# A change to a kernel

A Trainium2 kernel in raw Bass. Each change is traced through the code before it is run; then its result is given, and at the end why.

## The inputs

From the reference program:

~~~python
kernel_name = 'mk_decoder_postln_d1_seqx_r8_bb0b5a'
~~~

The reference program's inputs, by name, type and shape:

~~~text
x: float32 [16, 128, 128]
ctx_1024: float32 [16, 128, 128]
L0_attn_Wq: float32 [128, 128]
L0_attn_bq: float32 [128]
L0_attn_Wk: float32 [128, 128]
L0_attn_bk: float32 [128]
L0_attn_Wv: float32 [128, 128]
L0_attn_bv: float32 [128]
L0_attn_Wo: float32 [128, 128]
L0_attn_bo: float32 [128]
L0_attn_Weq: float32 [128, 128]
L0_attn_beq: float32 [128]
L0_attn_Wek: float32 [128, 128]
L0_attn_bek: float32 [128]
L0_attn_amp_w: float32 [16, 128]
L0_attn_amp_b: float32 [16]
L0_attn_ph_w: float32 [16, 128]
L0_attn_ph_b: float32 [16]
L0_attn_mix_w: float32 [16, 8, 8]
L0_attn_mix_b: float32 [16, 8]
L0_attn_ln_g: float32 [128]
L0_attn_ln_b: float32 [128]
L0_xattn_Wq: float32 [128, 128]
L0_xattn_bq: float32 [128]
L0_xattn_Wk: float32 [128, 128]
L0_xattn_bk: float32 [128]
L0_xattn_Wv: float32 [128, 128]
L0_xattn_bv: float32 [128]
L0_xattn_Wo: float32 [128, 128]
L0_xattn_bo: float32 [128]
L0_ffn_gate_w: float32 [16, 128]
L0_ffn_w1: float32 [16, 128, 64]
L0_ffn_w3: float32 [16, 128, 64]
L0_ffn_w2: float32 [16, 64, 128]
~~~

## The kernel

This version passes the check below. Parts that the changes do not touch are left out, as marked.

~~~python
import math
from contextlib import ExitStack
import concourse.bass as bass
from concourse import mybir
F32 = mybir.dt.float32
BF16 = mybir.dt.bfloat16
U8 = mybir.dt.uint8
ACT = mybir.ActivationFunctionType
ALU = mybir.AluOpType
AX = mybir.AxisListType
NB = 16
S = 128
D = 128
H = 16
HD = D // H
NE = 16
INTER = 64
TOPK = 4
EPS = 1e-5
SCALE = 1.0 / math.sqrt(HD)
ENT = 0.5
DECAY = 0.1
SUP = 0.3
GH = 4
NG = H // GH
Q_PART = (0, 0, 0, 1, 1, 2)
K_PART = (0, 1, 2, 0, 1, 0)
NP = len(Q_PART)
R1 = NP * 2 * HD
R2 = NP * HD
KC = NE * INTER // 128
TC = 512
NCH = NB * S // TC
WQ, WEQ, WK, WEK, WV, WO, XQ, XK, XV, XO = range(10)
VSZ = 2 * D + 2 * H
class Batch:
    def __init__(self, pair, par):
        self.pair, self.par = pair, par
        self.n = pair * 2 + par
    def back(self, lag):
        p = self.par - lag
        return Batch(self.pair + p // 2, p % 2)
    @property
    def live(self):
        return not isinstance(self.n, int) or 0 <= self.n < NB
def unit_back(b, g, lag):
    q = g - lag
    return b.back(-(q // NG)), q % NG
def build(nc, a, k, out):
    with ExitStack() as ctx:
        def sb(name, shape, dt=F32):
            return ctx.enter_context(nc.sbuf_tensor(name, shape, dt))
        def sem(name):
            return ctx.enter_context(nc.semaphore(name))
# ... lines 55 to 73 left out
        wo_t = sb("wo_t", [128, D])
# ... lines 75 to 104 left out
        stk = [sb(f"stk{p}", [128, 2, H, 2, S], BF16) for p in range(2)]
        stk2 = [stk[p][:].rearrange("p a h u t -> p a (h u t)")[:, :, 0:H * S].rearrange("p a (h t) -> p a h t", t=S)
                for p in range(2)]
        scr1 = [nc.dram_tensor(f"parts1_{p}", (2, 3, 2, 128, 2, S), BF16, kind="Internal").ap() for p in range(2)]
        scr2 = [nc.dram_tensor(f"parts2_{p}", (2, 3, 128, S), BF16, kind="Internal").ap() for p in range(2)]
        vmix = [sb(f"vmix{p}", [128, H, 2, HD]) for p in range(2)]
        mixa = sb("mixa", [128, D])
        mixb = sb("mixb", [128, D])
# ... lines 113 to 143 left out
        bank = [ctx.enter_context(nc.psum_tensor(f"bank{i}", [128, 512], F32)) for i in range(8)]
# ... lines 145 to 162 left out
        class Layer:
            def __init__(self, n, kinds, rows, spills):
# ... lines 165 to 172 left out
                self.rest = sem(f"rest{n}")
                self.mid = sem(f"mid{n}")
                self.low = sem(f"low{n}")
                self.spilled = sem(f"spilled{n}")
                self.stacked = [sem(f"stacked{n}{p}") for p in range(2)]
                self.scores = sem(f"scores{n}")
                self.picked = sem(f"picked{n}")
# ... lines 180 to 196 left out
        L1, L2 = Layer(1, slice(0, 3), R1, 3), Layer(2, slice(0, 1), R2, 1)
        rezeroed = sem("rezeroed")
        TAIL1, TAIL2 = 10, 5
# ... lines 200 to 220 left out
        FT = 10
        PE_QK, PE_BIAS, PE_W, PE_MIX, PE_SUP, PE_C, PE_VSZ = 1, 2, 5, 6, 10, 10, 14
        PE_V2 = PE_VSZ + NB
        PE_X = (3, 7, 8, 9)
        DV_STK0, DV_BIAS, DV_QK, DV_COLS, DV_MIX, DV_SUP, DV_WALL = 2, 5, 9, 13, 14, 27, 31
        DV_END = DV_WALL + NB + 6
        X_BANK, C_BANK, V_BANK = (4, 5, 7, 4), (5, 7, 4, 5), (7, 4, 5, 7)
# ... lines 228 to 230 left out
        def _(sp):
            sp.dma_start(ident[:], k["ident"]).then_inc(in_const, 16)
            def load_x(c, done):
                sp.dma_start(x_tok[:, 4 * c:4 * c + 4, :],
                             a["x"][4 * c:4 * c + 4].rearrange("b t d -> t b d")).then_inc(done, 16)
# ... lines 236 to 243 left out
            for c in range(4):
                sp.dma_start(c_tok[:, 4 * c:4 * c + 4, :],
                             a["ctx_1024"][4 * c:4 * c + 4].rearrange("b t d -> t b d")).then_inc(in_c, 16)
            sp.dma_start(sel_f[:], k["sel"].rearrange("p (c m) -> p c m", c=KC)).then_inc(in_ffn, 16)
            sp.dma_start(w1[:].rearrange("p (e i) -> p e i", e=NE),
                         a["L0_ffn_w1"].rearrange("e h i -> h e i")).then_inc(in_ffn, 16)
            sp.dma_start(w3[:].rearrange("p (e i) -> p e i", e=NE),
                         a["L0_ffn_w3"].rearrange("e h i -> h e i")).then_inc(in_ffn, 16)
            sp.dma_start(w2[:], a["L0_ffn_w2"].rearrange("(c e) i h -> (e i) c h", e=2)).then_inc(in_ffn, 16)
            def spill(L, b):
                sp.wait_ge(L.low, b.n + 1)
                plain = parts[b.par][:, :, :, 0, :].rearrange("p a c t -> p (a c) t")
                if L is L1:
                    to = scr1[b.par].rearrange("a c k p u t -> k p (a c) u t")
                    for tri in range(2):
                        sp.dma_start(to[0, :, :, tri, :], plain).then_inc(L.spilled, 16)
                    sp.dma_start(to[1], parts[b.par][:, :, :, 1:3, :].rearrange("p a c u t -> p (a c) u t")
                                 ).then_inc(L.spilled, 16)
                else:
                    sp.dma_start(scr2[b.par].rearrange("a c p t -> p (a c) t"), plain).then_inc(L.spilled, 16)
            def stack(L, b):
                sp.wait_ge(L.spilled, (b.n + 1) * L.spill_step)
                if not isinstance(b.n, int) or b.n >= 2:
                    sp.wait_ge(L.scores, NG * b.n - NG)
                if L is L1:
                    src = scr1[b.par].rearrange("a c k (f h) u t -> a c (k f) (h u t)", h=H)
                    dst = stk[b.par][:].rearrange("p a h u t -> p a (h u t)")
                else:
                    src = scr2[b.par].rearrange("a c (f h) t -> a c f (h t)", h=H)
                    dst = stk2[b.par].rearrange("p a h t -> p a (h t)")
                n = L.rows // NP
                for at, reps in ((0, 3), (3, 2), (5, 1)):
                    part = Q_PART[at]
                    sp.dma_start(dst[at * n:(at + reps) * n, 0, :],
                                 src[0, part].unsqueeze(0).broadcast_to([reps, n, src.shape[3]])
                                 ).then_inc(L.stacked[b.par], 16)
                    sp.dma_start(dst[at * n:(at + reps) * n, 1, :], src[1, 0:reps]
                                 ).then_inc(L.stacked[b.par], 16)
            def attention(L):
                def pair(p):
                    for par in range(2):
                        spill(L, Batch(p, par))
                        if L is L2 and isinstance(p, int):
                            sp.wait_ge(rezeroed, par + 1)
                        stack(L, Batch(p, par))
                pair(0)
                with sp.Fori(1, NB // 2) as p:
                    pair(p)
            sp.wait_ge(dve_set, DV_STK0)
            attention(L1)
            attention(L2)
            with sp.Fori(0, NCH) as c:
                sp.wait_ge(ftail, c * FT + FT)
                sp.dma_start(out[bass.ds(c * 4, 4)].rearrange("b t d -> t b d"), fout[:]).then_inc(stored, 16)
            sp.wait_ge(stored, 16 * NCH)
        @block.gpsimd
        def _(pool):
            def rows(dst, src):
                n = src.shape[0]
                pool.dma_start(dst, src.unsqueeze(0).broadcast_to([128, n])).then_inc(in_rows, 16)
            for r, n in enumerate(("L0_attn_bq", "L0_attn_beq", "L0_attn_bk", "L0_attn_bek", "L0_xattn_bq",
                                   "L0_xattn_bk", "L0_attn_bv")):
# ... lines 306 to 316 left out
            for p in range(2):
                pool.memset(vmix[p][:, :, 1, :], 1.0)
            def remainder(L, b):
                pool.wait_ge(L.high, b.n + 1)
                if not isinstance(b.n, int) or b.n >= 1:
                    pool.wait_ge(L.low, b.n)
                pool.tensor_tensor(rest[:, :, L.kinds, :], pf[:, :, L.kinds, :], parts[b.par][:, :, 0, L.kinds, :],
                                   ALU.subtract).then_inc(L.rest, 1)
            def lowest(L, b):
                pool.wait_ge(L.mid, b.n + 1)
                if not isinstance(b.n, int) or b.n >= 2:
                    pool.wait_ge(L.stacked[b.par], b.pair * L.stack_step)
                with nc.allow_low_precision(reason="the third of three parts"):
                    pool.tensor_tensor(parts[b.par][:, :, 2, L.kinds, :], rest[:, :, L.kinds, :],
                                       parts[b.par][:, :, 1, L.kinds, :], ALU.subtract).then_inc(L.low, 1)
            def mix_values(b):
                if isinstance(b.n, int) and b.n == 0:
                    pool.wait_ge(gate_step, 12)
                if not isinstance(b.n, int) or b.n >= 2:
                    pool.wait_ge(L1.pv, NG * b.n - NG)
                row = vsz[:, bass.ds(b.n, 1), :].rearrange("p b n -> p (b n)")
                val = row[:, 0:D]
                sup = row[:, D:2 * D].rearrange("p (h f) -> p h f", f=HD)
                c1 = coef[:, 0, bass.ds(b.n, 1), :].rearrange("p b h -> p (b h)").unsqueeze(2)
                c2 = coef[:, 1, bass.ds(b.n, 1), :].rearrange("p b h -> p (b h)").unsqueeze(2)
                ma = mixa[:].rearrange("p (h f) -> p h f", f=HD)
                mb = mixb[:].rearrange("p (h f) -> p h f", f=HD)
                pool.tensor_tensor(ma, sup, c1.broadcast_to([128, H, HD]), ALU.mult).then_inc(L1.v_step, 1)
                pool.tensor_tensor(mb[:, :, 1:HD], sup[:, :, 0:HD - 1], c2.broadcast_to([128, H, HD - 1]),
                                   ALU.mult).then_inc(L1.v_step, 1)
                pool.tensor_tensor(mb[:, :, 0:1], sup[:, :, HD - 1:HD], c2, ALU.mult).then_inc(L1.v_step, 1)
                pool.wait_ge(L1.v_step, b.n * 4 + 3)
                pool.tensor_tensor(mixc[:], mixa[:], mixb[:], ALU.add).then_inc(L1.v_step, 1)
                pool.wait_ge(L1.v_step, b.n * 4 + 4)
                pool.tensor_tensor(vmix[b.par][:, :, 0, :], mixc[:].rearrange("p (h f) -> p h f", f=HD),
                                   val.rearrange("p (h f) -> p h f", f=HD), ALU.add).then_inc(L1.v_ready, 1)
            def power(L, b, which, step, per, steps):
                pool.wait_ge(L.tail, b.n * steps + step)
                pool.tensor_tensor(rstd[:, which:which + 1], veps[:, which:which + 1], minus_half[:, 0:1],
                                   ALU.pow).then_inc(L.rstd, 1)
            def pair1(p):
                for par in range(2):
                    b = Batch(p, par)
                    ahead = b.back(-2)
                    if ahead.live:
                        remainder(L1, ahead)
                    if b.back(3).live:
                        power(L1, b.back(3), 0, 4, 2, TAIL1)
                    if ahead.live:
                        lowest(L1, ahead)
                    if b.back(3).live:
                        power(L1, b.back(3), 1, 9, 2, TAIL1)
                    if b.live:
                        mix_values(b)
            pair1(-1)
            pool.wait_ge(in_rows, 9 * 16)
            pool.wait_ge(in_x0, 16)
            pool.wait_ge(in_x, 3 * 16)
# ... lines 375 to 377 left out
                               ALU.add).then_inc(pool_set, 1)
            pair1(0)
            pair1(1)
            with pool.Fori(2, 7) as p:
                pair1(p)
            pair1(7)
            def residual_bias(lo, hi):
                pool.wait_ge(L1.tail, hi * TAIL1)
                pool.tensor_tensor(xb_all[:, lo:hi, :], x1[:, lo:hi, :],
                                   bo2[:].unsqueeze(1).broadcast_to([128, hi - lo, D]), ALU.add).then_inc(xb2, 1)
# ... lines 388 to 391 left out
            pair1(8)
            remainder(L2, Batch(0, 1))
            lowest(L2, Batch(0, 1))
            residual_bias(8, 12)
            pair1(9)
            residual_bias(12, NB)
            def values2(b):
                if isinstance(b.n, int) and b.n < 2:
                    pool.wait_ge(L1.pv, NG * NB)
                else:
                    pool.wait_ge(L2.pv, NG * b.n - NG)
                pool.tensor_copy(vmix[b.par][:, :, 0, :],
                                 v2_all[:, bass.ds(b.n, 1), :].rearrange("p b (h f) -> p (b h) f", f=HD)
                                 ).then_inc(L2.v_ready, 1)
            def pair2(p):
                for par in range(2):
                    b = Batch(p, par)
                    ahead = b.back(-2)
                    if ahead.live:
                        remainder(L2, ahead)
                        lowest(L2, ahead)
                    if b.back(1).live:
                        values2(b.back(1))
                    if b.back(3).live:
                        power(L2, b.back(3), 0, 4, 1, TAIL2)
            pair2(0)
            pair2(1)
            with pool.Fori(2, 7) as p:
                pair2(p)
            pair2(7)
            pair2(8)
            pair2(9)
            with pool.Fori(0, NCH) as c:
# ... lines 425 to 427 left out
        def _(pe):
            def project(L, b, decayed):
                if not isinstance(b.n, int) or b.n >= 1:
                    pe.wait_ge(L.proj_ev, b.n * 2)
                    if decayed:
                        pe.wait_ge(L.ent_ev, b.n * 2)
                xt = x_t[:, bass.ds(b.n * S, S)]
                if decayed:
                    for side in range(2):
                        for ent in range(2):
                            m = pe.matmul(bank[6][:, 256 * side + 128 * ent:256 * side + 128 * ent + 128],
                                          wqk1[:, side, ent, :, :].rearrange("p f h -> p (f h)"),
                                          xt, start=True, stop=True)
                else:
                    pe.matmul(bank[6][:, 0:128], xw_t[:, 0, :], xt, start=True, stop=True)
                    m = pe.matmul(bank[6][:, 128:256], xw_t[:, 1, :], c_t[:, bass.ds(b.n * S, S)],
                                  start=True, stop=True)
                m.then_inc(L.proj_done, 1)
            def score(L, b, g, decayed):
                u = b.n * NG + g
                if g == 0:
                    pe.wait_ge(L.stacked[b.par], b.pair * L.stack_step + L.stack_step)
                if not isinstance(u, int) or u >= 2:
                    pe.wait_ge(L.exped, u - 1)
                ops = stk[b.par][:, :, :, 0, :] if decayed else stk2[b.par]
                for j in range(GH):
                    m = pe.matmul(bank[g % 2][:, 128 * j:128 * j + 128], ops[:, 0, GH * g + j, :],
                                  ops[:, 1, GH * g + j, :], start=(j == 0), stop=True,
                                  skip_group_check=True)
                if decayed:
                    if not isinstance(u, int) or u >= 1:
                        pe.wait_ge(L.picked, u)
                    for j in range(GH):
                        m = pe.matmul(bank[2][:, 128 * j:128 * j + 128], stk[b.par][:, 0, GH * g + j, 1, :],
                                      stk[b.par][:, 1, GH * g + j, 1, :], start=True, stop=True)
                m.then_inc(L.scores, 1)
            def subtract_max(L, b, g):
                u = b.n * NG + g
                pe.wait_ge(L.maxed, u + 1)
                pe.matmul(bank[g % 2][:].rearrange("p (h t) -> p h t", h=GH), neg_ident[:],
                          shift[:, g % 2, :].unsqueeze(2).broadcast_to([128, GH, S]),
                          start=False, stop=True, skip_group_check=True).then_inc(L.shifted, 1)
            def turn(L, b, g):
                u = b.n * NG + g
                pe.wait_ge(L.exped, u + 1)
                if not isinstance(u, int) or u >= 1:
                    pe.wait_ge(L.turned_ev, u)
                for j in range(GH):
                    t = pe.transpose(bank[3][:, 128 * j:128 * j + 128], prob[g % 2][:, j, :], ident[:])
                t.then_inc(L.turned, 1)
# ... lines 478 to 489 left out
            def to_tokens(L, b, steps, read):
                pe.wait_ge(L.pv_ev, b.n + 1)
                if not isinstance(b.n, int) or b.n >= 1:
                    pe.wait_ge(L.tail, b.n * steps - steps + read)
                for g in range(NG):
                    t = pe.transpose(bank[7][:, 128 * g:128 * g + 128], pvs[:, g, :], ident[:])
                t.then_inc(L.o_tok, 1)
            def turn_out(L, b):
                pe.wait_ge(L.normed, b.n + 1)
                pe.transpose(bank[7][:, 0:128], attn_o[:], ident[:]).then_inc(L.o_t, 1)
            def out_product(L, b, w):
                pe.wait_ge(L.o_t_ev, b.n + 1)
                pe.matmul(bank[7][:, 128:256], attn_ot[:], w, start=True, stop=True).then_inc(L.o_out, 1)
            def pair(L, p, decayed, w, steps):
                for par in range(2):
                    bb = Batch(p, par)
                    for g in range(NG):
                        if g == 0 and bb.back(-2).live:
                            project(L, bb.back(-2), decayed)
                        b = bb.back(1)
                        if b.live:
                            score(L, b, g, decayed)
                        for lag, stage in ((1, subtract_max), (2, turn), (3, weigh)):
                            ub, ug = unit_back(b, g, lag)
                            if ub.live:
                                stage(L, ub, ug)
                        if g == 3 and bb.back(2).live:
                            to_tokens(L, bb.back(2), steps, 1)
                        if g == 0 and bb.back(3).live:
                            turn_out(L, bb.back(3))
                        if g == 1 and bb.back(3).live:
                            out_product(L, bb.back(3), w)
            def attention(L, decayed, w, steps, after_first, before_last, before_end):
                pair(L, 0, decayed, w, steps)
                after_first()
                pair(L, 1, decayed, w, steps)
                with pe.Fori(2, 7) as p:
                    pair(L, p, decayed, w, steps)
                pair(L, 7, decayed, w, steps)
                before_last()
                pair(L, 8, decayed, w, steps)
                before_end()
                pair(L, 9, decayed, w, steps)
# ... lines 533 to 540 left out
            def turn_x(c):
                for j in range(4):
                    t = pe.transpose(bank[X_BANK[c]][:, 128 * j:128 * j + 128], x_tok[:, 4 * c + j, :], ident[:])
                t.then_inc(pe_set, 1)
# ... lines 545 to 560 left out
            pe.wait_ge(in_x, 3 * 16)
            for c in range(1, 4):
                turn_x(c)
            pe.wait_ge(dve_set, DV_SUP)
            pe.matmul(bank[0][:, 0:128], wn[:, WV, :], mix_bd[:], start=True, stop=True)
            pe.matmul(bank[0][:, 128:256], bv_cols[:], mix_bd[:], start=True, stop=True).then_inc(pe_set, 1)
            pe.wait_ge(in_c, 4 * 16)
            for c in range(4):
# ... lines 569 to 590 left out
            pe.wait_ge(act_set, 8)
            def turn_chunk(x, c, to, done):
                for j in range(4):
                    t = pe.transpose(bank[to][:, 128 * j:128 * j + 128], x[:, 4 * c + j, :], ident[:])
                t.then_inc(done, 1)
            def turn_x1():
                pe.wait_ge(L1.proj_ev, 2 * NB)
                pe.wait_ge(L1.ent_ev, 2 * NB)
                for c in range(3):
                    pe.wait_ge(L1.tail, (4 * c + 4) * TAIL1)
                    if c >= 1:
                        pe.wait_ge(turn1_ev, c)
                    turn_chunk(x1, c, 6, turn1)
                pe.wait_ge(turn1_ev, 3)
                project(L2, Batch(0, 0), False)
            def turn_last_x1():
                pe.wait_ge(L1.tail, NB * TAIL1)
                pe.wait_ge(L1.picked, NG * NB)
                turn_chunk(x1, 3, 2, turn1)
            def logits(lo, hi, to):
                for b in range(lo, hi):
                    m = pe.matmul(bank[to][:, NE * (b - lo):NE * (b - lo) + NE], x_t[:, 128 * b:128 * b + 128],
                                  gate_t[:], start=True, stop=True)
                m.then_inc(route_mm, 1)
            def turn_shares(c, to):
                for j in range(4):
                    t = pe.transpose(bank[to][0:48, 64 * j:64 * j + 64].bitcast(BF16),
                                     s3[:, 4 * c + j, :, :].rearrange("p a e -> p (a e)"), ident_bf[:])
                t.then_inc(route_t, 1)
            def route_first():
                pe.wait_ge(L2.proj_ev, 2 * NB)
                pe.wait_ge(L2.tail, 8 * TAIL2)
                turn_chunk(x2, 0, 6, turn2)
                pe.wait_ge(turn1_ev, 4)
                turn_chunk(x2, 1, 2, turn2)
                pe.wait_ge(turn2_ev, 2)
                logits(0, NB // 2, 2)
            def shares_first():
                pe.wait_ge(route, RT_S3)
                turn_shares(0, 6)
                turn_shares(1, 2)
            def nothing():
                pass
            attention(L1, True, wo_t[:], TAIL1, nothing, turn_x1, lambda: project(L2, Batch(0, 1), False))
            attention(L2, False, xw_t[:, 3, :], TAIL2, turn_last_x1, route_first, shares_first)
            pe.wait_ge(L2.exped, NG * NB)
            pe.wait_ge(L2.turned_ev, NG * NB)
            pe.wait_ge(L2.pv_ev, NB)
            pe.wait_ge(route_ev, 2)
            pe.wait_ge(in_ffn, 4 * 16)
# ... lines 641 to 666 left out
            def chunk(c):
                for kk in range(KC):
                    up(c, kk)
                    if kk >= 1:
                        down_product(c, kk - 1)
                    elif not isinstance(c, int) or c >= 1:
                        down_product(c - 1, KC - 1)
# ... lines 674 to 690 left out
        def _(act):
# ... lines 692 to 697 left out
            def take_projection(L, b, decayed):
                act.wait_ge(L.proj_done, b.n + 1)
                if not isinstance(b.n, int) or b.n >= 1:
                    act.wait_ge(L.rest, b.n)
                layer = 0 if decayed else 1
                at = 256 if decayed else 128
                act.activation(pf[:, 0, 0, :], bank[6][:, 0:128], ACT.Identity, bias=bias_q[:, layer:layer + 1],
                               scale=SCALE).then_inc(L.proj_ev, 1)
                col = 2 if decayed else 5
                act.activation(pf[:, 1, 0, :], bank[6][:, at:at + 128], ACT.Identity,
                               bias=bias_t[:, col:col + 1]).then_inc(L.proj_ev, 1)
            def high(L, b, decayed):
                act.wait_ge(L.proj_ev, b.n * 2 + 2)
                if decayed:
                    act.wait_ge(L.ent_ev, b.n * 2 + 2)
                if not isinstance(b.n, int) or b.n >= 2:
                    act.wait_ge(L.spilled, b.n * L.spill_step - L.spill_step)
                act.copy(parts[b.par][:, :, 0, L.kinds, :], pf[:, :, L.kinds, :]).then_inc(L.high, 1)
            def middle(L, b):
                act.wait_ge(L.rest, b.n + 1)
                act.copy(parts[b.par][:, :, 1, L.kinds, :], rest[:, :, L.kinds, :]).then_inc(L.mid, 1)
            def exponent(L, b, g):
                u = b.n * NG + g
                act.wait_ge(L.shifted, u + 1)
                if not isinstance(u, int) or u >= 2:
                    act.wait_ge(L.turned, u - 1)
                act.activation(prob[g % 2][:].rearrange("p h t -> p (h t)"), bank[g % 2][:], ACT.Exp
                               ).then_inc(L.exped, 1)
            def take_turned(L, b, g):
                u = b.n * NG + g
                act.wait_ge(L.turned, u + 1)
                if not isinstance(u, int) or u >= 2:
                    act.wait_ge(L.pv, u - 1)
                act.copy(prob_t[g % 2][:].rearrange("p h t -> p (h t)"), bank[3][:]).then_inc(L.turned_ev, 1)
            def take_pv(L, b):
                act.wait_ge(L.pv, b.n * NG + NG)
                if not isinstance(b.n, int) or b.n >= 1:
                    act.wait_ge(L.o_tok, b.n)
                act.copy(pvs[:].rearrange("p g t -> p (g t)"), bank[4 + b.par][:]).then_inc(L.pv_ev, 1)
            def take_out(L, b):
                act.wait_ge(L.o_t, b.n + 1)
                if not isinstance(b.n, int) or b.n >= 1:
                    act.wait_ge(L.o_out, b.n)
                act.copy(attn_ot[:], bank[7][:, 0:128]).then_inc(L.o_t_ev, 1)
            def pair(L, p, decayed):
                for par in range(2):
                    bb = Batch(p, par)
                    for g in range(NG):
                        ahead = bb.back(-2)
                        if g == 0 and ahead.live:
                            take_projection(L, ahead, decayed)
                            if not decayed:
                                high(L, ahead, decayed)
                        if g == 2 and ahead.live and not decayed:
                            middle(L, ahead)
                        b = bb.back(1)
                        for lag, stage in ((1, exponent), (2, take_turned)):
                            ub, ug = unit_back(b, g, lag)
                            if ub.live:
                                stage(L, ub, ug)
                        if g == 1 and ahead.live and decayed:
                            high(L, ahead, decayed)
                        if g == 2 and bb.back(2).live:
                            take_pv(L, bb.back(2))
                        if g == 3 and ahead.live and decayed:
                            middle(L, ahead)
                        if L is L2 and isinstance(p, int) and (p, par, g) == (8, 0, 0):
                            route_exponent(0, NB // 2, 2)
                        if g == 0 and bb.back(3).live:
                            take_out(L, bb.back(3))
            def attention(L, decayed, after_first, before_last, before_end):
                pair(L, 0, decayed)
                after_first()
                pair(L, 1, decayed)
                with act.Fori(2, 7) as p:
                    pair(L, p, decayed)
                pair(L, 7, decayed)
                before_last()
                pair(L, 8, decayed)
                before_end()
                pair(L, 9, decayed)
            def take_x(c):
                act.wait_ge(pe_set, PE_X[c])
                act.copy(x_t[:, 512 * c:512 * c + 512], bank[X_BANK[c]][:]).then_inc(act_set, 1)
# ... lines 782 to 786 left out
                take_x(1 + par)
                middle(L1, Batch(0, par))
            take_x(3)
            for c in range(4):
                act.wait_ge(pe_set, PE_C + c + 1)
                act.copy(c_t[:, 512 * c:512 * c + 512], bank[C_BANK[c]][:]).then_inc(act_set, 1)
            act.wait_ge(dve_set, DV_WALL + NB)
# ... lines 794 to 801 left out
            def take_chunk(c, frm, made, done):
                act.wait_ge(made, c + 1)
                act.copy(x_t[:, 512 * c:512 * c + 512], bank[frm][:]).then_inc(done, 1)
            def first_parts2(par):
                take_projection(L2, Batch(0, par), False)
                high(L2, Batch(0, par), False)
                middle(L2, Batch(0, par))
            def take_x1():
                for c in range(3):
                    take_chunk(c, 6, turn1, turn1_ev)
                act.wait_ge(L1.rest, NB)
                act.wait_ge(L1.spilled, NB * L1.spill_step)
                first_parts2(0)
            def take_shares(c, frm):
                act.wait_ge(route_t, c + 1)
                act.copy(st[0:48, 512 * c:512 * c + 512], bank[frm][0:48, 0:256].bitcast(BF16)
                         ).then_inc(route_ev, 1)
            def take_x2():
                take_chunk(0, 6, turn2, turn2_ev)
                take_chunk(1, 2, turn2, turn2_ev)
            def route_exponent(lo, hi, steps):
                act.wait_ge(route, steps)
                act.activation(rt[:, 1, lo:hi, :], rt[:, 0, lo:hi, :], ACT.Exp).then_inc(route_exp, 1)
            def route_between():
                take_shares(0, 6)
                take_shares(1, 2)
            def nothing():
                pass
            attention(L1, True, nothing, take_x1, lambda: first_parts2(1))
            attention(L2, False, lambda: take_chunk(3, 2, turn1, turn1_ev), take_x2, route_between)
            def gate(c, kk):
                u = c * KC + kk
                act.wait_ge(gate_mm, u + 1)
                if not isinstance(u, int) or u >= 2:
                    act.wait_ge(glu, u - 1)
                act.activation(sg[kk % 2], bank[kk % 2][:], ACT.Silu).then_inc(silu, 1)
# ... lines 838 to 851 left out
        def _(dve):
            made = [0]
            def step(ins):
                made[0] += 1
                ins.then_inc(dve_set, 1)
                return made[0]
            def after(n):
                dve.wait_ge(dve_set, n)
            def carry():
                dve.memset(waiter[:, 0:1], 0.0)
            def entangled(b):
                dve.wait_ge(L1.proj_ev, b.n * 2 + 2)
                if not isinstance(b.n, int) or b.n >= 1:
                    dve.wait_ge(L1.rest, b.n)
                dve.memset(waiter[:, 1:2], 0.0)
                for side in range(2):
                    dve.scalar_tensor_tensor(
                        pf[:, side, 1:3, :],
                        bank[6][:, 256 * side + 128:256 * side + 256].unsqueeze(1).broadcast_to([128, 2, S]),
                        bias_t[:, 2 * side + 1:2 * side + 2], feat[:, side, :, :], ALU.add, ALU.mult
                        ).then_inc(L1.ent_ev, 1)
# ... lines 873 to 917 left out
            n = step(dve.tensor_copy(mix_bd[:], bank[3][:, 0:128]))
            assert n == DV_SUP
            entangled(Batch(0, 1))
            dve.wait_ge(in_rows, 9 * 16)
            step(dve.tensor_copy(row_bias[:, 0:D], row_in[:, 0:D]))
            step(dve.tensor_copy(row_bias[:, 2 * D:VSZ], row_in[:, 2 * D:VSZ]))
            dve.wait_ge(pe_set, PE_SUP)
# ... lines 925 to 951 left out
            def pick(L, b, g):
                u = b.n * NG + g
                dve.wait_ge(L.scores, u + 1)
                carry()
                dve.copy_predicated(bank[g % 2][:].rearrange("p (h t) -> p h t", h=GH),
                                    upper[:].unsqueeze(1).broadcast_to([128, GH, S]),
                                    bank[2][:].rearrange("p (h t) -> p h t", h=GH)).then_inc(L.picked, 1)
            def maximum(L, b, g, decayed):
                u = b.n * NG + g
                if decayed:
                    dve.wait_ge(L.picked, u + 1)
                else:
                    dve.wait_ge(L.scores, u + 1)
                if not isinstance(u, int) or u >= 2:
                    dve.wait_ge(L.shifted, u - 1)
                with nc.allow_low_precision(reason="the shift cancels"):
                    dve.tensor_reduce(shift[:, g % 2, :], bank[g % 2][:].rearrange("p (h t) -> p h t", h=GH),
                                      AX.X, ALU.max).then_inc(L.maxed, 1)
            def divide(L, b):
                dve.wait_ge(L.o_tok, b.n + 1)
                o = bank[7][:].rearrange("p (h r) -> p h r", r=32)
                dve.reciprocal(rden[:], o[:, :, HD:HD + 1].rearrange("p h r -> p (h r)")).then_inc(L.norm_step, 1)
                dve.wait_ge(L.norm_step, b.n + 1)
                if not isinstance(b.n, int) or b.n >= 1:
                    dve.wait_ge(L.o_t, b.n)
                dve.tensor_tensor(attn_o[:].rearrange("p (h f) -> p h f", f=HD), o[:, :, 0:HD],
                                  rden[:].unsqueeze(2).broadcast_to([128, H, HD]), ALU.mult).then_inc(L.normed, 1)
# ... lines 979 to 995 left out
            def norm_out(L, b, which, src, dst, steps, need):
                dve.wait_ge(L.rstd, need)
                dve.tensor_scalar(dst[:, bass.ds(b.n, 1), :].rearrange("p b n -> p (b n)"), src,
                                  mv[:, which, 0:1], rstd[:, which:which + 1],
                                  ALU.subtract, ALU.mult).then_inc(L.tail, 1)
# ... lines 1001 to 1011 left out
            def pair1(p):
                for par in range(2):
                    bb = Batch(p, par)
                    for g in range(NG):
                        b = bb.back(1)
                        if b.live:
                            pick(L1, b, g)
                            maximum(L1, b, g, True)
                        if g == 0 and bb.back(-2).live:
                            entangled(bb.back(-2))
                        if g == 3 and bb.back(2).live:
                            divide(L1, bb.back(2))
                        if g == 2 and bb.back(3).live:
                            residual(L1, bb.back(3), TAIL1)
                        if g == 3 and bb.back(3).live:
                            inner(bb.back(3))
                        if g == 1 and bb.back(4).live:
                            c = bb.back(4)
                            norm_out(L1, c, 1, res2[:], x1, TAIL1, c.n * 2 + 2)
            def pair2(p):
                for par in range(2):
                    bb = Batch(p, par)
                    for g in range(NG):
                        b = bb.back(1)
                        if b.live:
                            maximum(L2, b, g, False)
                        if g == 3 and bb.back(2).live:
                            divide(L2, bb.back(2))
                        if g == 2 and bb.back(3).live:
                            residual(L2, bb.back(3), TAIL2)
                        if g == 3 and bb.back(3).live:
                            c = bb.back(3)
                            norm_out(L2, c, 0, res[:], x2, TAIL2, c.n + 1)
                        if isinstance(p, int) and p == 8:
                            route_stage(NG * par + g, 0, NB // 2, 2)
            dve.wait_ge(pool_set, 2)
            pair1(0)
            pair1(1)
            with dve.Fori(2, 7) as p:
                pair1(p)
            pair1(7)
            dve.wait_ge(L1.scores, NG * NB - NG)
            dve.memset(stk2[0], 0.0).then_inc(rezeroed, 1)
            pair1(8)
# ... lines 1056 to 1061 left out
            def rstep(ins):
                done[0] += 1
                ins.then_inc(route, 1)
                dve.wait_ge(route, done[0])
            def route_stage(n, lo, hi, at):
                def by_expert(t):
                    return t.unsqueeze(2).broadcast_to([128, hi - lo, NE])
# ... lines 1069 to 1101 left out
                else:
# ... lines 1103 to 1106 left out
                    rstep(dve.tensor_copy(s3[:, lo:hi, 2, :], r[1]))
            def scan(r, src, sh, dst):
                rstep(dve.tensor_copy(r[dst][:, :, 0:sh], r[src][:, :, 0:sh]))
                rstep(dve.tensor_tensor(r[dst][:, :, sh:NE], r[src][:, :, sh:NE], r[src][:, :, 0:NE - sh], ALU.add))
            pair2(0)
            dve.wait_ge(xb2, 3)
            pair2(1)
            with dve.Fori(2, 7) as p:
                pair2(p)
            pair2(7)
            pair2(8)
            pair2(9)
            assert done[0] == RT_S3, done[0]
# ... lines 1120 to 1150 left out
            def chunk(c):
                for kk in range(KC):
                    glu_step(c, kk)
                    if kk in (1, 3) and (not isinstance(c, int) or c >= 1):
                        finish(c - 1, kk // 2)
                    if isinstance(c, int) and c == 1:
                        route_stage(kk, NB // 2, NB, 7)
# ... lines 1158 to 1163 left out
_OUTS = [((NB, S, D), "float32")]
def kernel(**inputs):
# ... lines 1166 to 1172 left out
        for tri, way in ((0, 1.0), (1, -1.0)):
# ... lines 1174 to 1190 left out
    for name in inputs:
        v = _np.ascontiguousarray(inputs[name])
        arrays[f"in_{name}_dram"] = v
        args[name] = nc.dram_tensor(f"in_{name}_dram", v.shape, _mybir.dt.from_np(v.dtype), kind="ExternalInput").ap()
    for name, v in consts.items():
        v = _np.ascontiguousarray(v.astype(_np.float32))
        arrays[f"const_{name}_dram"] = v
        kargs[name] = nc.dram_tensor(f"const_{name}_dram", v.shape, _mybir.dt.from_np(v.dtype), kind="ExternalInput").ap()
    outs = []
    for i, (shape, dtype) in enumerate(_OUTS):
        outs.append(nc.dram_tensor(f"out_{i}_dram", shape, _mybir.dt.from_np(_np.dtype(dtype)), kind="ExternalOutput").ap())
# ... lines 1202 to 1205 left out
~~~

## The check

Each version is built for the chip and then run in the instruction-level simulator with its race detector on. The run must end, and the outputs must be finite and agree with the reference within bounds. A version can fail by a data race, a semaphore race, a deadlock, NaN or inf, wrong values, a read of memory that it has not written, or a refusal by the build. The simulator fills memory that was never written with NaN and refuses most reads of bytes that still belong to an earlier tile.

## Change 1, to the kernel above

~~~diff
--- before.py
+++ after.py
@@ -105,8 +105,8 @@
         stk = [sb(f"stk{p}", [128, 2, H, 2, S], BF16) for p in range(2)]
         stk2 = [stk[p][:].rearrange("p a h u t -> p a (h u t)")[:, :, 0:H * S].rearrange("p a (h t) -> p a h t", t=S)
                 for p in range(2)]
-        scr1 = [nc.dram_tensor(f"parts1_{p}", (2, 3, 2, 128, 2, S), BF16, kind="Internal").ap() for p in range(2)]
-        scr2 = [nc.dram_tensor(f"parts2_{p}", (2, 3, 128, S), BF16, kind="Internal").ap() for p in range(2)]
+        scr1 = nc.dram_tensor("parts1_dram", (NB, 2, 3, 2, 128, 2, S), BF16, kind="Internal").ap()
+        scr2 = nc.dram_tensor("parts2_dram", (NB, 2, 3, 128, S), BF16, kind="Internal").ap()
         vmix = [sb(f"vmix{p}", [128, H, 2, HD]) for p in range(2)]
         mixa = sb("mixa", [128, D])
         mixb = sb("mixb", [128, D])
@@ -254,22 +254,22 @@
                 sp.wait_ge(L.low, b.n + 1)
                 plain = parts[b.par][:, :, :, 0, :].rearrange("p a c t -> p (a c) t")
                 if L is L1:
-                    to = scr1[b.par].rearrange("a c k p u t -> k p (a c) u t")
+                    to = scr1[bass.ds(b.n, 1)].rearrange("b a c k p u t -> k p (b a c) u t")
                     for tri in range(2):
                         sp.dma_start(to[0, :, :, tri, :], plain).then_inc(L.spilled, 16)
                     sp.dma_start(to[1], parts[b.par][:, :, :, 1:3, :].rearrange("p a c u t -> p (a c) u t")
                                  ).then_inc(L.spilled, 16)
                 else:
-                    sp.dma_start(scr2[b.par].rearrange("a c p t -> p (a c) t"), plain).then_inc(L.spilled, 16)
+                    sp.dma_start(scr2[bass.ds(b.n, 1)].rearrange("b a c p t -> p (b a c) t"), plain).then_inc(L.spilled, 16)
             def stack(L, b):
                 sp.wait_ge(L.spilled, (b.n + 1) * L.spill_step)
                 if not isinstance(b.n, int) or b.n >= 2:
                     sp.wait_ge(L.scores, NG * b.n - NG)
                 if L is L1:
-                    src = scr1[b.par].rearrange("a c k (f h) u t -> a c (k f) (h u t)", h=H)
+                    src = scr1[bass.ds(b.n, 1)].rearrange("b a c k (f h) u t -> a (b c) (k f) (h u t)", h=H)
                     dst = stk[b.par][:].rearrange("p a h u t -> p a (h u t)")
                 else:
-                    src = scr2[b.par].rearrange("a c (f h) t -> a c f (h t)", h=H)
+                    src = scr2[bass.ds(b.n, 1)].rearrange("b a c (f h) t -> a (b c) f (h t)", h=H)
                     dst = stk2[b.par].rearrange("p a h t -> p a (h t)")
                 n = L.rows // NP
                 for at, reps in ((0, 3), (3, 2), (5, 1)):
@@ -282,13 +282,17 @@
             def attention(L):
                 def pair(p):
                     for par in range(2):
-                        spill(L, Batch(p, par))
-                        if L is L2 and isinstance(p, int):
+                        b = Batch(p, par)
+                        if b.back(-1).live:
+                            spill(L, b.back(-1))
+                        if L is L2 and isinstance(p, int) and p == 0:
                             sp.wait_ge(rezeroed, par + 1)
-                        stack(L, Batch(p, par))
+                        stack(L, b)
+                spill(L, Batch(0, 0))
                 pair(0)
-                with sp.Fori(1, NB // 2) as p:
+                with sp.Fori(1, NB // 2 - 1) as p:
                     pair(p)
+                pair(NB // 2 - 1)
             sp.wait_ge(dve_set, DV_STK0)
             attention(L1)
             attention(L2)
@@ -324,8 +328,6 @@
                                    ALU.subtract).then_inc(L.rest, 1)
             def lowest(L, b):
                 pool.wait_ge(L.mid, b.n + 1)
-                if not isinstance(b.n, int) or b.n >= 2:
-                    pool.wait_ge(L.stacked[b.par], b.pair * L.stack_step)
                 with nc.allow_low_precision(reason="the third of three parts"):
                     pool.tensor_tensor(parts[b.par][:, :, 2, L.kinds, :], rest[:, :, L.kinds, :],
                                        parts[b.par][:, :, 1, L.kinds, :], ALU.subtract).then_inc(L.low, 1)
@@ -357,18 +359,19 @@
             def pair1(p):
                 for par in range(2):
                     b = Batch(p, par)
-                    ahead = b.back(-2)
-                    if ahead.live:
-                        remainder(L1, ahead)
+                    if b.back(-2).live:
+                        lowest(L1, b.back(-2))
                     if b.back(3).live:
                         power(L1, b.back(3), 0, 4, 2, TAIL1)
-                    if ahead.live:
-                        lowest(L1, ahead)
-                    if b.back(3).live:
                         power(L1, b.back(3), 1, 9, 2, TAIL1)
+                    if b.back(-3).live:
+                        remainder(L1, b.back(-3))
                     if b.live:
                         mix_values(b)
-            pair1(-1)
+            for par in range(2):
+                remainder(L1, Batch(0, par))
+                lowest(L1, Batch(0, par))
+            remainder(L1, Batch(1, 0))
             pool.wait_ge(in_rows, 9 * 16)
             pool.wait_ge(in_x0, 16)
             pool.wait_ge(in_x, 3 * 16)
@@ -378,8 +381,9 @@
                                ALU.add).then_inc(pool_set, 1)
             pair1(0)
             pair1(1)
-            with pool.Fori(2, 7) as p:
+            with pool.Fori(2, 6) as p:
                 pair1(p)
+            pair1(6)
             pair1(7)
             def residual_bias(lo, hi):
                 pool.wait_ge(L1.tail, hi * TAIL1)
@@ -392,6 +396,7 @@
             pair1(8)
             remainder(L2, Batch(0, 1))
             lowest(L2, Batch(0, 1))
+            remainder(L2, Batch(1, 0))
             residual_bias(8, 12)
             pair1(9)
             residual_bias(12, NB)
@@ -406,18 +411,19 @@
             def pair2(p):
                 for par in range(2):
                     b = Batch(p, par)
-                    ahead = b.back(-2)
-                    if ahead.live:
-                        remainder(L2, ahead)
-                        lowest(L2, ahead)
+                    if b.back(-2).live:
+                        lowest(L2, b.back(-2))
                     if b.back(1).live:
                         values2(b.back(1))
                     if b.back(3).live:
                         power(L2, b.back(3), 0, 4, 1, TAIL2)
+                    if b.back(-3).live:
+                        remainder(L2, b.back(-3))
             pair2(0)
             pair2(1)
-            with pool.Fori(2, 7) as p:
+            with pool.Fori(2, 6) as p:
                 pair2(p)
+            pair2(6)
             pair2(7)
             pair2(8)
             pair2(9)
@@ -504,8 +510,8 @@
                 for par in range(2):
                     bb = Batch(p, par)
                     for g in range(NG):
-                        if g == 0 and bb.back(-2).live:
-                            project(L, bb.back(-2), decayed)
+                        if g == 2 and bb.back(-3).live:
+                            project(L, bb.back(-3), decayed)
                         b = bb.back(1)
                         if b.live:
                             score(L, b, g, decayed)
@@ -523,8 +529,9 @@
                 pair(L, 0, decayed, w, steps)
                 after_first()
                 pair(L, 1, decayed, w, steps)
-                with pe.Fori(2, 7) as p:
+                with pe.Fori(2, 6) as p:
                     pair(L, p, decayed, w, steps)
+                pair(L, 6, decayed, w, steps)
                 pair(L, 7, decayed, w, steps)
                 before_last()
                 pair(L, 8, decayed, w, steps)
@@ -561,6 +568,7 @@
             pe.wait_ge(in_x, 3 * 16)
             for c in range(1, 4):
                 turn_x(c)
+            project(L1, Batch(1, 0), True)
             pe.wait_ge(dve_set, DV_SUP)
             pe.matmul(bank[0][:, 0:128], wn[:, WV, :], mix_bd[:], start=True, stop=True)
             pe.matmul(bank[0][:, 128:256], bv_cols[:], mix_bd[:], start=True, stop=True).then_inc(pe_set, 1)
@@ -593,7 +601,7 @@
                 for j in range(4):
                     t = pe.transpose(bank[to][:, 128 * j:128 * j + 128], x[:, 4 * c + j, :], ident[:])
                 t.then_inc(done, 1)
-            def turn_x1():
+            def project_first():
                 pe.wait_ge(L1.proj_ev, 2 * NB)
                 pe.wait_ge(L1.ent_ev, 2 * NB)
                 for c in range(3):
@@ -603,6 +611,9 @@
                     turn_chunk(x1, c, 6, turn1)
                 pe.wait_ge(turn1_ev, 3)
                 project(L2, Batch(0, 0), False)
+            def project_second():
+                project(L2, Batch(0, 1), False)
+                project(L2, Batch(1, 0), False)
             def turn_last_x1():
                 pe.wait_ge(L1.tail, NB * TAIL1)
                 pe.wait_ge(L1.picked, NG * NB)
@@ -631,7 +642,7 @@
                 turn_shares(1, 2)
             def nothing():
                 pass
-            attention(L1, True, wo_t[:], TAIL1, nothing, turn_x1, lambda: project(L2, Batch(0, 1), False))
+            attention(L1, True, wo_t[:], TAIL1, nothing, project_first, project_second)
             attention(L2, False, xw_t[:, 3, :], TAIL2, turn_last_x1, route_first, shares_first)
             pe.wait_ge(L2.exped, NG * NB)
             pe.wait_ge(L2.turned_ev, NG * NB)
@@ -743,24 +754,19 @@
                 for par in range(2):
                     bb = Batch(p, par)
                     for g in range(NG):
-                        ahead = bb.back(-2)
-                        if g == 0 and ahead.live:
-                            take_projection(L, ahead, decayed)
-                            if not decayed:
-                                high(L, ahead, decayed)
-                        if g == 2 and ahead.live and not decayed:
-                            middle(L, ahead)
+                        if g == 2 and bb.back(-3).live:
+                            take_projection(L, bb.back(-3), decayed)
                         b = bb.back(1)
                         for lag, stage in ((1, exponent), (2, take_turned)):
                             ub, ug = unit_back(b, g, lag)
                             if ub.live:
                                 stage(L, ub, ug)
-                        if g == 1 and ahead.live and decayed:
-                            high(L, ahead, decayed)
+                        if g == 3 and bb.back(-3).live:
+                            high(L, bb.back(-3), decayed)
                         if g == 2 and bb.back(2).live:
                             take_pv(L, bb.back(2))
-                        if g == 3 and ahead.live and decayed:
-                            middle(L, ahead)
+                        if g == 0 and bb.back(-2).live:
+                            middle(L, bb.back(-2))
                         if L is L2 and isinstance(p, int) and (p, par, g) == (8, 0, 0):
                             route_exponent(0, NB // 2, 2)
                         if g == 0 and bb.back(3).live:
@@ -769,8 +775,9 @@
                 pair(L, 0, decayed)
                 after_first()
                 pair(L, 1, decayed)
-                with act.Fori(2, 7) as p:
+                with act.Fori(2, 6) as p:
                     pair(L, p, decayed)
+                pair(L, 6, decayed)
                 pair(L, 7, decayed)
                 before_last()
                 pair(L, 8, decayed)
@@ -787,6 +794,8 @@
                 take_x(1 + par)
                 middle(L1, Batch(0, par))
             take_x(3)
+            take_projection(L1, Batch(1, 0), True)
+            high(L1, Batch(1, 0), True)
             for c in range(4):
                 act.wait_ge(pe_set, PE_C + c + 1)
                 act.copy(c_t[:, 512 * c:512 * c + 512], bank[C_BANK[c]][:]).then_inc(act_set, 1)
@@ -812,6 +821,10 @@
                 act.wait_ge(L1.rest, NB)
                 act.wait_ge(L1.spilled, NB * L1.spill_step)
                 first_parts2(0)
+            def take_second():
+                first_parts2(1)
+                take_projection(L2, Batch(1, 0), False)
+                high(L2, Batch(1, 0), False)
             def take_shares(c, frm):
                 act.wait_ge(route_t, c + 1)
                 act.copy(st[0:48, 512 * c:512 * c + 512], bank[frm][0:48, 0:256].bitcast(BF16)
@@ -827,7 +840,7 @@
                 take_shares(1, 2)
             def nothing():
                 pass
-            attention(L1, True, nothing, take_x1, lambda: first_parts2(1))
+            attention(L1, True, nothing, take_x1, take_second)
             attention(L2, False, lambda: take_chunk(3, 2, turn1, turn1_ev), take_x2, route_between)
             def gate(c, kk):
                 u = c * KC + kk
@@ -918,6 +931,7 @@
             n = step(dve.tensor_copy(mix_bd[:], bank[3][:, 0:128]))
             assert n == DV_SUP
             entangled(Batch(0, 1))
+            entangled(Batch(1, 0))
             dve.wait_ge(in_rows, 9 * 16)
             step(dve.tensor_copy(row_bias[:, 0:D], row_in[:, 0:D]))
             step(dve.tensor_copy(row_bias[:, 2 * D:VSZ], row_in[:, 2 * D:VSZ]))
@@ -1017,8 +1031,8 @@
                         if b.live:
                             pick(L1, b, g)
                             maximum(L1, b, g, True)
-                        if g == 0 and bb.back(-2).live:
-                            entangled(bb.back(-2))
+                        if g == 2 and bb.back(-3).live:
+                            entangled(bb.back(-3))
                         if g == 3 and bb.back(2).live:
                             divide(L1, bb.back(2))
                         if g == 2 and bb.back(3).live:
@@ -1047,8 +1061,9 @@
             dve.wait_ge(pool_set, 2)
             pair1(0)
             pair1(1)
-            with dve.Fori(2, 7) as p:
+            with dve.Fori(2, 6) as p:
                 pair1(p)
+            pair1(6)
             pair1(7)
             dve.wait_ge(L1.scores, NG * NB - NG)
             dve.memset(stk2[0], 0.0).then_inc(rezeroed, 1)
@@ -1111,8 +1126,9 @@
             pair2(0)
             dve.wait_ge(xb2, 3)
             pair2(1)
-            with dve.Fori(2, 7) as p:
+            with dve.Fori(2, 6) as p:
                 pair2(p)
+            pair2(6)
             pair2(7)
             pair2(8)
             pair2(9)
~~~

### Trace

1. Inventory, in diff order.
   - DRAM scratch: `scr1`, `scr2` go from one buffer per parity to one slice per batch.
   - `spill` and `stack` index them with `bass.ds(b.n, 1)`.
   - SP `attention`: `spill` runs one batch ahead of `stack`. The first spill and last pair are peeled, and the `rezeroed` waits are limited to p == 0.
   - Pool `lowest`: the wait on `L.stacked` is removed.
   - Pool `pair1`/`pair2`: `lowest(b+2)` then later `remainder(b+3)`. The prologue is rewritten, a `remainder(L2, Batch(1, 0))` is added, and loops end at 6.
   - PE: `project(b+3)` at g 2 (bank 6), one added prologue projection, and `project_second`.
   - ACT: `take_projection` at g 2, `high` at g 3, `middle(b+2)` at g 0, plus `take_second`.
   - DVE: `entangled(b+3)` at g 2, one more in the prologue, and loops peeled.

2. Scratch shapes. `scr1[bass.ds(b.n, 1)]` is [1, 2, 3, 2, 128, 2, 128]. The spill view is k, p, (1·2·3)=6, u, t, matching `plain` at [128, 6, 128]. The stack view is a, 3, 128/16·2, (h u t); for part q it has n = R1/6 = 96·2/12 = 16 rows of 16·2·128 = 4096 elements, as before. In `"b a c ... -> a (b c)"` the b axis has size 1, so the merge is harmless in address terms. The range 0..15 lies within NB = 16, and the printed lines show no out-of-bounds index.

3. Removed wait in `lowest`. It held back the third part of batch b until stack(b-2) had finished. With one parity buffer in DRAM, that protected `scr` from the following spill. Now batch b writes its own slice, so that hazard is gone. Is `parts[b.par]` still protected against the spill of b-2 that reads it? `high` waits for `b.n * L.spill_step - L.spill_step`; for b = 2 in L1 that is 48, where batch 0 adds three DMAs of 16. The protection now rests on that count alone, so the order of spills needs tracing.

4. Bank 6 in the prologue. PE `project(L1, Batch(1, 0))` waits `proj_ev` ≥ 4 and `ent_ev` ≥ 4. DVE supplies `ent_ev` 4 in `entangled(Batch(0, 1))`, just after the `mix_bd` copy that is DV_SUP; that copy stands before anything PE issues past its new projection. ACT takes the projection after `take_x(3)`, waiting `rest` ≥ 2, which Pool's prologue gives. x_t columns 256..383 are in chunk 0, already used by batch 0. No cycle shows in the printed lines.

5. Steady state on Pool, PE, ACT and DVE, at position bb = 4. PE projects batch 7 at g 2 after `proj_ev` 14; ACT takes it after `rest` 7, meaning remainder(6), done at Pool position 3. DVE's `entangled(7)` at g 2 waits `proj_ev` 16, ACT's `high(7)` at g 3 waits `ent_ev` 16, and Pool's `remainder(7)` comes at position 4. `middle(7)` comes at ACT position 5 and `lowest(7)` at Pool position 5. `rest` is rewritten only after `L.low` ≥ 7. Counts agree. Both `power` calls now precede remainder(7); they need DVE tail steps of batch 1 at g 2 and g 3 of position 4, which do not depend on remainder(7). Last trips: b.back(-3) is live to bb = 12, position pair 6 par 0; peeling pair 6 drops bb = 13 correctly.

6. Layer change. PE `project_second` projects L2 batches 1 and 2 with waits 2 and 4 on `L2.proj_ev`. ACT's `first_parts2(1)` issues its projection before its `middle`, so value 4 arrives. ACT then waits `L2.spilled` ≥ 16 for `high(2)`; SP reaches spill(L2, 0) after L1's last stack, whose score wait is 4·15 − 4 = 56. Pool's added remainder gets `L2.high` 3. SP's L2 stacks 0 and 1 still wait `rezeroed` 1 and 2, since both are in p == 0. The second increment's line is omitted, but its count is unchanged. This raises no deadlock.

7. Now the SP order, by hand, for L1 with spill_step 48, since one spill is three DMAs.
   - `spill(L, Batch(0, 0))`: waits `low` ≥ 1, then issues 3 DMAs, `spilled` heading to 48.
   - `pair(0)`, par 0: `spill(L, b.back(-1))` is spill(1). It waits `low` ≥ 2 only, then issues 3 DMAs heading to 96.
   - `stack(0)`: `sp.wait_ge(L.spilled, (b.n + 1) * L.spill_step)` waits 48.
   Does anything on SP or in the chain to `low` 2 require spill(0) to have landed? `lowest(1)` needs mid(1), rest(1) and high(1); `high` has its `spilled` wait only for b.n ≥ 2. Nothing does. Six DMAs, with up to 96 increments, can be in flight while the threshold is 48.

8. Can other increments meet that 48? The Trainium skill's DMA page says each DMA's 16 counts come from engines finishing independently, completion is not FIFO per issuing engine, and a wait can pass on the later DMA's early completions when two share a semaphore. So 40 from spill(0) plus 8 from spill(1) satisfy it while part of `scr1[0]` is unwritten; stack(0) then reads it. Both spills being on SP gives no ordering.

9. Middle trip, b = 6: stack(5) waited 288 with spill(6) outstanding. Then spill(7) is issued, and stack(6) waits 336 while spill(7) may add up to 384. The ambiguity recurs. Does ACT's `high(7)` wait close it? It waits 288, satisfied by a mix of spills 5 and 6, and is itself ambiguous. L2 repeats this with step 16: spill(0) and spill(1) share `L2.spilled` when stack(0) waits 16. Only the final trip is clean, since b.back(-1) is dead at b = 15 and 768 is the full total.

10. Did the old order have the same overlap? It issued spill(b), then stack(b) waited for the full issued total before spill(b+1), so every wait was exact. By contrast `L.stacked` is split by parity, with reuse gated by `scores`, because two stacks do overlap. `L.spilled` has no such split, so the overlap introduced here is uncovered.

11. Weighing. The compute pipeline's waits balance, and the batch-sized scratch removes the DRAM overwrite. The fault met first is the first stack's wait on `L1.spilled` ≥ 48, reachable by increments of two unordered spills. The consequent stale or unwritten DRAM read is possible but depends on timing, whereas the ambiguous wait is structural. The forecast is a semaphore race.

Verdict before the run: it fails with a semaphore race (chance of passing: 8 in 100).

### Result

The version failed with a semaphore race.

~~~text
SemaphoreRace: Activation (I-3597) waits for semaphore $125 spilled1 >= 48, which can be met by SP (I-77) (incremented it to 16), SP (I-78) (incremented it to 32), SP (I-79) (incremented it to 48) and also by SP (I-79) (incremented it to 48), SP (I-81) (incremented it to 64), SP (I-82) (incremented it to 80): on hardware the wait may pass after either.
~~~

## Trying a fix

Steps 7 to 9 found this. The message's `spilled1 >= 48` is ACT's `high` for batch 2, not SP's stack: I-77 to I-79 fit spill(0), I-81 and I-82 spill(1). Parity semaphores make `stack`, `high` and `take_x1` count exact totals, keeping the early spill.

~~~diff
--- before.py
+++ after.py
@@ -174,5 +174,5 @@
                 self.mid = sem(f"mid{n}")
                 self.low = sem(f"low{n}")
-                self.spilled = sem(f"spilled{n}")
+                self.spilled = [sem(f"spilled{n}{p}") for p in range(2)]
                 self.stacked = [sem(f"stacked{n}{p}") for p in range(2)]
                 self.scores = sem(f"scores{n}")
@@ -257,11 +257,11 @@
                     to = scr1[bass.ds(b.n, 1)].rearrange("b a c k p u t -> k p (b a c) u t")
                     for tri in range(2):
-                        sp.dma_start(to[0, :, :, tri, :], plain).then_inc(L.spilled, 16)
+                        sp.dma_start(to[0, :, :, tri, :], plain).then_inc(L.spilled[b.par], 16)
                     sp.dma_start(to[1], parts[b.par][:, :, :, 1:3, :].rearrange("p a c u t -> p (a c) u t")
-                                 ).then_inc(L.spilled, 16)
+                                 ).then_inc(L.spilled[b.par], 16)
                 else:
-                    sp.dma_start(scr2[bass.ds(b.n, 1)].rearrange("b a c p t -> p (b a c) t"), plain).then_inc(L.spilled, 16)
+                    sp.dma_start(scr2[bass.ds(b.n, 1)].rearrange("b a c p t -> p (b a c) t"), plain).then_inc(L.spilled[b.par], 16)
             def stack(L, b):
-                sp.wait_ge(L.spilled, (b.n + 1) * L.spill_step)
+                sp.wait_ge(L.spilled[b.par], b.pair * L.spill_step + L.spill_step)
                 if not isinstance(b.n, int) or b.n >= 2:
                     sp.wait_ge(L.scores, NG * b.n - NG)
@@ -723,5 +723,5 @@
                     act.wait_ge(L.ent_ev, b.n * 2 + 2)
                 if not isinstance(b.n, int) or b.n >= 2:
-                    act.wait_ge(L.spilled, b.n * L.spill_step - L.spill_step)
+                    act.wait_ge(L.spilled[b.par], b.pair * L.spill_step)
                 act.copy(parts[b.par][:, :, 0, L.kinds, :], pf[:, :, L.kinds, :]).then_inc(L.high, 1)
             def middle(L, b):
@@ -820,5 +820,6 @@
                     take_chunk(c, 6, turn1, turn1_ev)
                 act.wait_ge(L1.rest, NB)
-                act.wait_ge(L1.spilled, NB * L1.spill_step)
+                for par in range(2):
+                    act.wait_ge(L1.spilled[par], NB // 2 * L1.spill_step)
                 first_parts2(0)
             def take_second():
~~~

Spill(b+2) is issued only after stack(b) waited for the earlier total of that parity, and it waits for `low` of its own batch, which follows `high(b+2)`. Each parity ends L1 at 8 · 48 = 384, which `take_x1` awaits twice. The risks are two more semaphores, a use of `L.spilled` in a left-out line, and a fault in the deeper pipeline that the first one hid. The recounted order shows none, so passing is likely. Chance of passing: 84 in 100.

The patched version passed the check.

The run confirms that the printed waits pass with one `spilled` semaphore per parity, and that no second fault shows in this check; the patched version was not run on a chip. The patch cures the fault and adds no order beyond it. It keeps the early spill and the per-batch scratch, and gives up only two more semaphores. The L2 and `take_x1` hunks were not tested alone.

## Why change 1 failed

The rule comes from the Trainium skill's DMA page: two DMAs in flight on one semaphore can fill each other's count, so a wait proves that one of them landed only when every increment that it does not count is ordered after the wait or after the increments that it counts. Before the change, `stack(b)` waited for everything issued before SP issued `spill(b+1)`. The counts of `spill(b+1)` therefore came after those of `spill(b)`, which protected the count in `high` even where both spills had been issued.

A chip would be exposed: `high(2)` could overwrite `parts[0]` under `spill(0)`, and `stack(0)` could read unlanded `scr1` data.

The trace in hindsight. The forecast of a semaphore race was right. Steps 7 and 8 decided it, and step 9 also called ACT's `high` wait "itself ambiguous".

Step 11 is false in "The fault met first is the first stack's wait on `L1.spilled` ≥ 48": the message names an Activation wait, which is `high` for batch 2. The stack wait shares the cause.

The first result did not settle the claims of no deadlock in steps 4 and 6, but the patched version keeps that schedule and passed. The L2 repeat named in step 9 is closed there as well, as L2's `spilled` is also split by parity.

To carry over. When a DMA producer is moved ahead of the wait that used to separate it from the previous one, recheck every wait on their shared semaphore, on all engines: every increment that a wait does not count must be ordered after that wait or after the increments that it counts. A wait for everything issued so far, before the next DMA is issued, gives that order, and so does a semaphore for each in-flight buffer if its reuse is ordered in the same way.
